# A change to a kernel

A Trainium2 kernel in Tile. Each change is traced through the code before it is run; then its result is given, and at the end why.

## The inputs

From the reference program:

~~~python
kernel_name = 'mk_conv_preact_d2_conv_nchw512_769f76'
~~~

The reference program's inputs, by name, type and shape:

~~~text
x: float32 [2, 512, 64, 64]
L0_conv_dw_w: float32 [512, 1, 3, 3]
L0_conv_dw_b: float32 [512]
L0_conv_ln_g: float32 [512]
L0_conv_ln_b: float32 [512]
L0_conv_off_w: float32 [512, 288]
L0_conv_off_b: float32 [288]
L0_conv_mask_w: float32 [512, 144]
L0_conv_mask_b: float32 [144]
L0_conv_in_w: float32 [512, 512]
L0_conv_in_b: float32 [512]
L0_conv_out_w: float32 [512, 512]
L0_conv_out_b: float32 [512]
L1_conv_Wq: float32 [64, 512]
L1_conv_Wk: float32 [64, 512]
L1_conv_Wv: float32 [512, 512]
L1_conv_align_w: float32 [64]
L1_conv_Wfc: float32 [512, 512]
L1_conv_bfc: float32 [512]
L1_conv_gamma: float32 [512]
L1_conv_beta: float32 [512]
~~~

## The kernel

This version passes the check below. Parts that the changes do not touch are left out, as marked.

~~~python
from collections import deque
from contextlib import ExitStack
import concourse.bass as bass
import concourse.tile as tile
from concourse import mybir
from concourse.masks import make_identity
from concourse._compat import with_exitstack
F32 = mybir.dt.float32
I32 = mybir.dt.int32
AF = mybir.ActivationFunctionType
ALU = mybir.AluOpType
AX = mybir.AxisListType
PSUM = bass.MemoryType.PSUM
DRAM = bass.MemoryType.DRAM
P = 128
NB = 2
C = 512
KB = C // P
H = W = 64
S = H * W
WP = W + 2
NPOS = WP * WP
XPL = 4420
G = 16
CG = C // G
NP = 9
GP = G * NP
CH = 512
NCH = S // CH
ROWS = CH // W
NT = S // P
NQ = NPOS // P
QLAST = NQ * P
CORNERS = (0, 1, WP, WP + 1)
DQ = 64
RND = 12582912.0
EPS = 1e-5
@with_exitstack
def general_path(ctx: ExitStack, tc: tile.TileContext, t_in: dict, out: bass.AP):
# ... lines 40 to 42 left out
    const = ctx.enter_context(tc.tile_pool(name="const", bufs=1))
    dram = ctx.enter_context(tc.tile_pool(name="dram", bufs=1, space=DRAM))
    tables = [dram.tile([NPOS * G, 4 * CG], F32, name=f"table{n}") for n in range(NB)]
    x1_d = [dram.tile([NCH, P, KB, CH], F32, name=f"x1_{n}") for n in range(NB)]
    c0_d = dram.tile([NCH, P, KB, CH], F32, name="c0")
    def load(name, shape, src=None, pool=const):
        t = pool.tile(shape, F32, name=f"{name}_sb")
        nc.sync.dma_start(t, t_in[name] if src is None else src)
        return t
    def load_w(name, cols, pool):
        return load(name, [P, KB, cols], t_in[name].rearrange("(kb p) m -> p kb m", p=P), pool)
    gmat = load("gmat", [P, P])
    ident = const.tile([P, P], F32, name="ident")
    make_identity(nc, ident)
    eps = const.tile([P, 1], F32, name="eps")
    nc.vector.memset(eps, EPS)
    stats2 = [const.tile([P, KB, NCH, 6], F32, name=f"stats2_{n}") for n in range(NB)]
    def group_norm(mv, k, small, psum):
        p1 = psum.tile([P, CH], F32, tag="st", name="gn_p1")
        nc.tensor.matmul(p1[:, : 2 * k], gmat, mv.rearrange("p k s -> p (k s)"), start=True, stop=True)
        gm = small.tile([P, k, 2], F32, name=f"gn_gm{k}")
        nc.vector.tensor_copy(gm.rearrange("p k s -> p (k s)"), p1[:, : 2 * k])
        d = small.tile([P, k], F32, name=f"gn_d{k}")
        nc.vector.tensor_sub(d, mv[:, :, 0], gm[:, :, 0])
        nc.vector.tensor_mul(d, d, d)
        p2 = psum.tile([P, CH], F32, tag="st", name="gn_p2")
        nc.tensor.matmul(p2[:, :k], gmat, d, start=True, stop=True)
        var = small.tile([P, k], F32, name=f"gn_var{k}")
        nc.vector.tensor_add(var, gm[:, :, 1], p2[:, :k])
        nc.scalar.activation(var, var, AF.Sqrt, bias=eps)
        sc = small.tile([P, k], F32, name=f"gn_sc{k}")
        nc.vector.reciprocal(sc, var)
        bi = small.tile([P, k], F32, name=f"gn_bi{k}")
        nc.vector.scalar_tensor_tensor(bi, gm[:, :, 0], -1.0, sc, ALU.mult, ALU.mult)
        return sc, bi
    with ExitStack() as l0:
        wp = l0.enter_context(tc.tile_pool(name="l0w", bufs=1))
        big = l0.enter_context(tc.tile_pool(name="l0big", bufs=4))
        cv = l0.enter_context(tc.tile_pool(name="l0conv", bufs=2))
        gp = l0.enter_context(tc.tile_pool(name="l0gather", bufs=4))
        sm = l0.enter_context(tc.tile_pool(name="l0small", bufs=2))
        ps = l0.enter_context(tc.tile_pool(name="l0ps", bufs=2, space=PSUM))
        xp = wp.tile([P, KB, XPL], F32, name="xp")
        for kb in range(KB):
# ... lines 87 to 104 left out
        ones = wp.tile([P, P], F32, name="ones_c")
        nc.vector.memset(ones, 1.0 / C)
        def build_table(n):
            for kb in range(KB):
                raw = []
                st = sm.tile([P, 8, 6], F32, name="gn_st")
                for h in range(2):
                    t = big.tile([P, S // 2], F32, tag="big", name="xraw")
# ... lines 113 to 116 left out
                mv = sm.tile([P, 1, 2], F32, name="gn_mv")
# ... lines 118 to 128 left out
            if QLAST < NPOS:
                z = sm.tile([(NPOS - QLAST) * G, 4 * CG], F32, name="zeros")
                nc.vector.memset(z, 0.0)
                nc.sync.dma_start(rows[QLAST * G :, :], z)
            for k in range(NQ):
                quad = big.tile([P, G, 4, CG], F32, tag="big", name="quad")
                for j, d in enumerate(CORNERS):
                    pq = ps.tile([P, C], F32, tag="mm", bufs=4, name="pq")
# ... lines 137 to 152 left out
        def features(n, ch):
            a = cv.tile([P, KB, CH], F32, tag="conv", name="conv")
            for kb in range(KB):
                acc = a[:, kb, :].rearrange("p (r c) -> p r c", c=W)
                img = xp[:, kb, :NPOS].rearrange("p (r c) -> p r c", c=WP)
                for tap in range(9):
                    r0 = ch * ROWS + tap // 3
                    src = img[:, r0 : r0 + ROWS, tap % 3 : tap % 3 + W]
                    wt = dw_w[:, kb, tap : tap + 1]
                    if tap == 0:
                        nc.vector.tensor_scalar(acc, src, wt, dw_b[:, kb : kb + 1], ALU.mult, ALU.add)
                    else:
                        nc.vector.scalar_tensor_tensor(acc, src, wt, acc, ALU.mult, ALU.add)
                yield
            def mean_over_c(src):
                p = ps.tile([P, CH], F32, tag="st", name="p_mean")
                for kb in range(KB):
                    nc.tensor.matmul(p, ones, src[:, kb, :], start=(kb == 0), stop=(kb == KB - 1))
                return p
            mu = mean_over_c(a)
            nc.vector.tensor_sub(a, a, mu.unsqueeze(1).to_broadcast([P, KB, CH]))
            f = cv.tile([P, KB, CH], F32, tag="feat", name="feat")
            nc.scalar.activation(f, a, AF.Square)
            yield
            var = mean_over_c(f)
            rstd = sm.tile([P, CH], F32, name="rstd", bufs=1)
            nc.scalar.activation(rstd, var, AF.Sqrt, bias=eps)
            nc.vector.reciprocal(rstd, rstd)
            yield
            nc.vector.tensor_mul(a, a, rstd.unsqueeze(1).to_broadcast([P, KB, CH]))
            for kb in range(KB):
                nc.scalar.activation(
                    f[:, kb, :], a[:, kb, :], AF.Gelu,
                    bias=ln_b[:, kb : kb + 1], scale=ln_g[:, kb : kb + 1],
                )
            feats[n, ch] = f
            yield
        points = {}
        def sampling(n, t):
            f = feats[n, t // 4]
            cols = slice((t % 4) * P, (t % 4 + 1) * P)
            po = ps.tile([P, C], F32, tag="mm", bufs=4, name="po")
# ... lines 195 to 198 left out
            xy = sm.tile([P, 2 * GP], F32, name="xy")
# ... lines 200 to 203 left out
            m = sm.tile([P, G, NP], F32, name="m")
# ... lines 205 to 207 left out
            r = sm.tile([P, 2 * GP], F32, name="r")
# ... lines 209 to 211 left out
            pos = sm.tile([P, GP], F32, name="pos", bufs=1)
            nc.vector.scalar_tensor_tensor(pos, r[:, GP:], float(WP), r[:, :GP], ALU.mult, ALU.add)
            idx = sm.tile([P, GP], I32, name="idx")
            nc.vector.scalar_tensor_tensor(idx, pos, float(G), gidx, ALU.mult, ALU.add)
            yield
            sx = sm.tile([P, G], F32, name="sx")
# ... lines 218 to 224 left out
            wt = sm.tile([P, GP, 4], F32, name="wt")
            lo = sm.tile([P, GP], F32, name="lo", bufs=1)
            hi = sm.tile([P, GP], F32, name="hi", bufs=1)
# ... lines 228 to 236 left out
        def step(queue):
            while queue:
                try:
                    next(queue[0])
                    return
                except StopIteration:
                    queue.popleft()
        def drain(queue):
            while queue:
                step(queue)
# ... lines 247 to 250 left out
        for n in range(NB):
            for t in range(NT):
                ch, sub = divmod(t, 4)
                if sub == 0:
                    res = big.tile([P, KB, CH], F32, tag="big", name="res")
                    nc.sync.dma_start(res, x_v[n, :, :, ch * CH : (ch + 1) * CH])
                    dT = big.tile([P, KB, CH], F32, tag="big", name="dT")
# ... lines 258 to 265 left out
                acc = sm.tile([P, G, CG], F32, name="acc")
                for g in range(G):
                    v = gp.tile([P, NP, 4 * CG], F32, name="v")
# ... lines 269 to 282 left out
                pt = ps.tile([P, KB, P], F32, tag="tr", name="p_tr")
# ... lines 284 to 286 left out
                if sub == 3:
                    for cb in range(KB):
                        py = ps.tile([P, C], F32, tag="mm", bufs=4, name="py")
# ... lines 290 to 304 left out
    with ExitStack() as l1:
        xc = l1.enter_context(tc.tile_pool(name="xc", bufs=10))
        bnp = l1.enter_context(tc.tile_pool(name="bnp", bufs=1))
        gamma = load("L1_conv_gamma", [P, KB], None, bnp)
        beta = load("L1_conv_beta", [P, KB], None, bnp)
        bst = bnp.tile([P, KB, NB * NCH, 6], F32, name="bst")
        last = []
        with ExitStack() as at:
            aw = at.enter_context(tc.tile_pool(name="l1w", bufs=1))
            kv = at.enter_context(tc.tile_pool(name="l1kv", bufs=1))
            wk2 = at.enter_context(tc.tile_pool(name="l1work", bufs=2))
            ps = at.enter_context(tc.tile_pool(name="l1ps", bufs=2, space=PSUM))
# ... lines 317 to 321 left out
            ones = aw.tile([P, P], F32, name="ones_k")
            nc.vector.memset(ones, 1.0)
            nmz = aw.tile([P, 4, DQ + 1], F32, name="nmz")
            nc.vector.memset(nmz, 0.0)
            wv = xc.tile([P, KB, C], F32, tag="xc", name="wv")
            nc.sync.dma_start(wv, t_in["L1_conv_Wv"].rearrange("(kb p) m -> p kb m", p=P))
            wc = aw.tile([P, KB, C], F32, name="wc")
            for cb in range(KB):
                pw = ps.tile([P, C], F32, tag="mm", name="pw")
# ... lines 331 to 336 left out
            for n in range(NB):
                mv = wk2.tile([P, KB, 2], F32, name="mv2")
# ... lines 339 to 341 left out
                kT = kv.tile([DQ + 1, S], F32, name="kT")
                nc.vector.memset(kT[DQ : DQ + 1, :], 1.0)
                vt = kv.tile([P, S // P, C], F32, name="vt")
                xs = []
                for ch in range(NCH):
                    xt = xc.tile([P, KB, CH], F32, tag="xc", name="xt")
# ... lines 348 to 354 left out
                    pk = ps.tile([P, CH], F32, tag="mm", name="pk")
# ... lines 356 to 360 left out
                    for sub in range(4):
                        pv = ps.tile([P, C], F32, tag="av", bufs=4, name="pv")
# ... lines 363 to 368 left out
                def queries(qb):
                    pq = ps.tile([P, CH], F32, tag="mm", name="pq")
# ... lines 371 to 374 left out
                    q = wk2.tile([DQ + 1, CH], F32, name="q")
                    nc.scalar.activation(q[:DQ, :], pq[:DQ, :], AF.Tanh)
                    nc.vector.tensor_scalar(q[:DQ, :], q[:DQ, :], al, None, ALU.mult)
                    mx = wk2.tile([P, 4, NCH], F32, name="mx")
                    for qi in range(4):
                        for j in range(NCH):
                            pm = ps.tile([P, CH], F32, tag="mm", name="pm")
# ... lines 382 to 387 left out
                    pn = ps.tile([P, CH], F32, tag="mm", name="pn")
# ... lines 389 to 393 left out
                for qb in range(NCH):
                    qn = queries(qb + 1) if qb + 1 < NCH else None
                    av = [ps.tile([P, CH], F32, tag="av", bufs=4, name=f"av{cb}") for cb in range(KB)]
                    tot = wk2.tile([P, CH], F32, name="tot", bufs=1)
                    def probs(kt):
                        pS = ps.tile([P, CH], F32, tag="st", name="pS")
                        nc.tensor.matmul(pS, kT[:, kt * P : (kt + 1) * P], q, start=True, stop=True)
                        e = wk2.tile([P, CH], F32, name="e", bufs=3)
                        nc.scalar.activation(e, pS, AF.Exp)
                        if kt == 0:
                            nc.vector.tensor_copy(tot, e)
                        else:
                            nc.vector.tensor_add(tot, tot, e)
                        return e
# ... lines 408 to 416 left out
                    pr = ps.tile([P, CH], F32, tag="mm", name="pr")
                    nc.tensor.matmul(pr, ones, tot, start=True, stop=True)
                    rin = wk2.tile([P, CH], F32, name="rin", bufs=1)
                    nc.vector.reciprocal(rin, pr)
                    ct = xc.tile([P, KB, CH], F32, tag="xc", name="ct")
                    for cb in range(KB):
                        nc.vector.tensor_mul(ct[:, cb, :], av[cb], rin)
                        pf = ps.tile([P, CH], F32, tag="mm", name="pf")
# ... lines 425 to 438 left out
        fin = l1.enter_context(tc.tile_pool(name="fin", bufs=4))
        bmv = bnp.tile([P, KB, 2], F32, name="bmv")
        for kb in range(KB):
            nc.vector.bn_aggr(bmv[:, kb, :], bst[:, kb, :, :].rearrange("p a b -> p (a b)"))
        bsc = bnp.tile([P, KB], F32, name="bsc")
# ... lines 444 to 446 left out
        bsh = bnp.tile([P, KB], F32, name="bsh")
        nc.vector.tensor_mul(bsh, bmv[:, :, 0], bsc)
        nc.vector.tensor_sub(bsh, beta, bsh)
        for n in reversed(range(NB)):
            for ch in range(NCH):
                xr = fin.tile([P, KB, CH], F32, name="xr")
                nc.sync.dma_start(xr, x1_d[n][ch])
                if n + 1 < NB:
                    ct = fin.tile([P, KB, CH], F32, name="cr")
# ... lines 456 to 465 left out
WIN = W + 4
PR, PC = 4, 8
SY, SX = PR + 4, PC + 4
SN = SY * SX
PX = W // PC
SEL0 = (PR - 1) * SX + PC - 1
NW = 25
NSEQ = NB * NCH
SUM_MAX = 1e20
SCORE_MAX = 40.0
@with_exitstack
def kernel_body(ctx: ExitStack, tc: tile.TileContext, t_in: dict, out: bass.AP):
    nc = tc.nc
    keep = ctx.enter_context(tc.tile_pool(name="keep", bufs=1))
    far = keep.tile([P, NSEQ], F32, name="far")
    sums = keep.tile([P, 2, 4 * G], F32, name="sums")
    nc.vector.memset(sums, 0.0)
    al = keep.tile([DQ, 2], F32, name="al_f")
# ... lines 484 to 487 left out
    with tc.tile_pool(name="flag", bufs=1) as fp, tc.tile_pool(name="flagps", bufs=1, space=PSUM) as fps:
        ident = fp.tile([P, P], F32, name="ident_f")
        make_identity(nc, ident)
        om1 = fp.tile([P, 1], F32, name="om1")
        nc.vector.tensor_reduce(om1, far, AX.X, ALU.max)
        nc.vector.tensor_scalar(om1, om1, 0.0, 2.0, ALU.is_gt, ALU.mult)
        sm1 = fp.tile([P, 1], F32, name="sm1")
# ... lines 495 to 497 left out
        pt = fps.tile([1, P], F32, name="pt_f")
        nc.tensor.transpose(pt, om1, ident)
        om2 = fp.tile([1, 1], F32, name="om2")
        nc.vector.tensor_reduce(om2, pt, AX.X, ALU.max)
        pa = fps.tile([1, 1], F32, name="pa_f")
        nc.tensor.matmul(pa, al[:, 1:2], al[:, 0:1], start=True, stop=True)
        nc.vector.tensor_max(om2, om2, pa)
        beyond = keep.tile([1, 1], I32, name="beyond")
# ... lines 506 to 511 left out
def window_path(ctx: ExitStack, tc: tile.TileContext, t_in: dict, out: bass.AP, far: bass.AP, sums: bass.AP):
# ... lines 513 to 515 left out
    const = ctx.enter_context(tc.tile_pool(name="wconst", bufs=1))
    dram = ctx.enter_context(tc.tile_pool(name="wdram", bufs=1, space=DRAM))
    x1_d = [dram.tile([NCH, P, KB, CH], F32, name=f"wx1_{n}") for n in range(NB)]
    c0_d = dram.tile([NCH, P, KB, CH], F32, name="wc0")
    wc_d = dram.tile([P, KB, C], F32, name="wvfc")
    v_d = [[dram.tile([P, 7, C // 2], F32, name=f"wv{n}_{k}") for k in range(S // P // 2)] for n in range(NB)]
    def load(name, shape, src=None, pool=const, **kw):
        t = pool.tile(shape, F32, name=f"{name}_sb", **kw)
        nc.sync.dma_start(t, t_in[name] if src is None else src)
        return t
    def load_w(name, cols, pool, **kw):
        return load(name, [P, KB, cols], t_in[name].rearrange("(kb p) m -> p kb m", p=P), pool, **kw)
    gmat = load("gmat", [P, P])
    ident = const.tile([P, P], F32, name="ident")
    make_identity(nc, ident)
    eps = const.tile([P, 1], F32, name="eps")
    nc.vector.memset(eps, EPS)
    stats2 = [const.tile([P, KB, NCH, 6], F32, name=f"stats2_{n}") for n in range(NB)]
    norm0 = []
    early = const.tile([P, 2, CH], F32, name="early")
    wkq = early.rearrange("p a q -> p (a q)")[:, : KB * 3 * DQ].rearrange("p (kb k d) -> p kb k d", kb=KB, k=3)
    al = const.tile([P, 1], F32, name="al2")
    def group_norm_steps(mv, k, small, psum, result):
        p1 = psum.tile([P, CH], F32, tag="mm", name="gn_p1")
        nc.tensor.matmul(p1[:, : 2 * k], gmat, mv.rearrange("p k s -> p (k s)"), start=True, stop=True)
        yield
        gm = small.tile([P, k, 2], F32, name=f"gn_gm{k}")
        nc.vector.tensor_copy(gm.rearrange("p k s -> p (k s)"), p1[:, : 2 * k])
        d = small.tile([P, k], F32, name=f"gn_d{k}")
# ... lines 545 to 547 left out
        p2 = psum.tile([P, CH], F32, tag="mm", name="gn_p2")
        nc.tensor.matmul(p2[:, :k], gmat, d, start=True, stop=True)
        yield
        var = small.tile([P, k], F32, name=f"gn_var{k}")
# ... lines 552 to 554 left out
        sc = small.tile([P, k], F32, name=f"gn_sc{k}")
        nc.vector.reciprocal(sc, var)
        bi = small.tile([P, k], F32, name=f"gn_bi{k}")
        nc.vector.scalar_tensor_tensor(bi, gm[:, :, 0], -1.0, sc, ALU.mult, ALU.mult)
        result += [sc, bi]
    def group_norm(mv, k, small, psum):
        result = []
        for _ in group_norm_steps(mv, k, small, psum, result):
            pass
        return result
    with ExitStack() as l0:
        wp = l0.enter_context(tc.tile_pool(name="w0w", bufs=1))
        io = l0.enter_context(tc.tile_pool(name="w0io", bufs=1))
        cv = l0.enter_context(tc.tile_pool(name="w0conv", bufs=1))
        sm = l0.enter_context(tc.tile_pool(name="w0small", bufs=1))
        ps = l0.enter_context(tc.tile_pool(name="w0ps", bufs=4, space=PSUM))
        xt_d = [dram.tile([WIN, WIN, C], F32, name=f"xt_{n}") for n in range(NB)]
        xn = wp.tile([P, KB, ROWS + 2, W], F32, name="xn")
        in_w = wp.tile([P, KB, C], F32, name="in_w")
        bt = wp.tile([P, G, 2 * PX, PR * PC], F32, name="bt")
        awT = wp.tile([P, G, P], F32, name="awT")
        img = [bt.rearrange("p g q d -> p (g q d)")[:, h * S : (h + 1) * S] for h in range(2)]
        img += [
            io.tile([P, PX, C], F32, tag="patch", name=f"img{h}", bufs=2).rearrange("p q c -> p (q c)") for h in range(2)
        ]
        for kb in range(KB):
            for h in range(2):
                eng = nc.sync if h else nc.scalar
                eng.dma_start(img[kb][:, h * (S // 2) : (h + 1) * (S // 2)], x_v[0, :, kb, h * (S // 2) : (h + 1) * (S // 2)])
        nc.sync.dma_start(in_w, t_in["L0_conv_in_w"].rearrange("(kb p) m -> p kb m", p=P))
        in_b = load("L0_conv_in_b", [P, KB], t_in["L0_conv_in_b"].rearrange("(kb p) -> p kb", p=P), wp)
        dw_w = load("L0_conv_dw_w", [P, KB, 9], None, wp)
        dw_b = load("L0_conv_dw_b", [P, KB], None, wp)
        ln_g = load("L0_conv_ln_g", [P, KB], None, wp)
        ln_b = load("L0_conv_ln_b", [P, KB], None, wp)
        om_w = wp.tile([P, KB, 3, NP, G], F32, name="om_w_pg")
        om_b = wp.tile([P, 3, NP, G], F32, name="om_b_pg")
        om_w0 = cv.tile([P, KB, 3 * GP], F32, tag="feat", name="om_w_sb")
        nc.sync.dma_start(om_w0, t_in["om_w"].rearrange("(kb p) m -> p kb m", p=P))
        om_b0 = cv.tile([P, 3 * GP], F32, tag="dT", name="om_b_sb", bufs=2)
        nc.sync.dma_start(om_b0, t_in["om_b"].partition_broadcast(P))
        for kb in range(KB):
            nc.gpsimd.tensor_copy(om_w[:, kb], om_w0[:, kb].rearrange("p (a g k) -> p a k g", a=3, k=NP))
# ... lines 598 to 600 left out
        ones = wp.tile([P, P], F32, name="ones_c")
        nc.vector.memset(ones, 1.0 / C)
        id32 = wp.tile([P, 32], F32, name="id32")
# ... lines 604 to 606 left out
        sel = wp.tile([P, SEL0 + SN], F32, name="sel")
# ... lines 608 to 612 left out
        edge = io.tile([P, C], F32, tag="res", name="edge", bufs=4)
        nc.sync.dma_start(edge, t_in["L0_conv_in_b"].partition_broadcast(P))
        nc.vector.tensor_scalar(edge, edge, -1.0, None, ALU.mult)
        for n in range(NB):
            for e in (0, 1, WIN - 2, WIN - 1):
                nc.sync.dma_start(xt_d[n][e], edge[:WIN, :])
                nc.sync.dma_start(xt_d[n][2 : H + 2, e, :], edge[:H, :])
        gn = {}
        def image_stats(n):
            mv = sm.tile([P, KB, 2], F32, name="gn_mv")
            room = [early[:, 0], early[:, 1], io.tile([P, CH], F32, name="xraw")] if n else []
            pieces, ahead = deque((kb, h) for kb in range(KB) for h in range(NCH)), deque()
            for kb in range(KB):
                st = sm.tile([P, NCH, 6], F32, name="gn_st")
                for h in range(NCH):
                    if n == 0:
                        t = img[kb][:, h * CH : (h + 1) * CH]
                    else:
                        while len(ahead) < 3 and pieces:
                            k2, h2 = pieces.popleft()
                            ahead.append(room[len(pieces) % 3])
                            nc.scalar.dma_start(ahead[-1], x_v[n, :, k2, h2 * CH : (h2 + 1) * CH])
                        t = ahead.popleft()
                    nc.vector.bn_stats(st[:, h, :], t)
                    yield
                nc.vector.bn_aggr(mv[:, kb, :], st.rearrange("p a b -> p (a b)"))
            yield
            result = []
            yield from group_norm_steps(mv, KB, sm, ps, result)
            sc, bi = result
            gn[n] = [sm.tile([P, KB], F32, name=f"gn_{k}{n}") for k in ("scale", "bias")]
            nc.vector.tensor_copy(gn[n][0], sc)
            nc.vector.tensor_copy(gn[n][1], bi)
        def project(i):
            n, ch = divmod(i, NCH)
            sc, bi = gn[n]
            lo, hi = max(ch * ROWS - 1, 0), min(ch * ROWS + ROWS + 1, H)
            r0 = lo - (ch * ROWS - 1)
            raws = deque()
            def read(kb):
                if i == 0:
                    raws.append(img[kb][:, lo * W : hi * W].rearrange("p (r c) -> p r c", c=W))
                else:
                    t = io.tile([P, ROWS + 2, W], F32, name="raw", bufs=3)
                    nc.sync.dma_start(t[:, : hi - lo, :].rearrange("p r c -> p (r c)"), x_v[n, :, kb, lo * W : hi * W])
                    raws.append(t[:, : hi - lo, :])
            for kb in range(3):
                read(kb)
            yield
            if ch == 0:
                nc.gpsimd.memset(xn[:, :, 0, :], 0.0)
            if ch == NCH - 1:
                nc.gpsimd.memset(xn[:, :, ROWS + 1, :], 0.0)
            for kb in range(KB):
                nc.scalar.activation(
                    xn[:, kb, r0 : r0 + hi - lo, :], raws.popleft(),
                    AF.Identity, bias=bi[:, kb : kb + 1], scale=sc[:, kb : kb + 1],
                )
                if kb + 3 < KB:
                    read(kb + 3)
                yield
            for t in range(ROWS // 2):
                pq = ps.tile([P, C], F32, tag="mm", name="pq")
                for kb in range(KB):
                    nc.tensor.matmul(
                        pq, xn[:, kb, 1 + 2 * t : 3 + 2 * t, :].rearrange("p r c -> p (r c)"), in_w[:, kb, :],
                        start=(kb == 0), stop=(kb == KB - 1),
                    )
                yield
                xj = io.tile([P, C], F32, name="xj", bufs=2)
                nc.scalar.copy(xj, pq)
                for r in range(2):
                    nc.sync.dma_start(xt_d[n][2 + ch * ROWS + 2 * t + r, 2 : W + 2, :], xj[r * W : (r + 1) * W, :])
                yield
        feats = {}
        def features(i):
            a = cv.tile([P, KB, CH], F32, tag="conv", name="conv")
            def tap_of(kb, tap):
                dy, dx = tap // 3, tap % 3 - 1
                acc = a[:, kb, :].rearrange("p (r c) -> p r c", c=W)
                src = xn[:, kb, dy : dy + ROWS, max(dx, 0) : W + min(dx, 0)]
                return acc[:, :, max(-dx, 0) : W + min(-dx, 0)], src, dw_w[:, kb, tap : tap + 1]
            for kb in range(KB):
                dst, src, wt = tap_of(kb, 1)
                nc.scalar.activation(dst, src, AF.Identity, bias=dw_b[:, kb : kb + 1], scale=wt)
            yield
            for kb in range(KB):
                for tap in (0, 2, 3, 4, 5, 6, 7, 8):
                    dst, src, wt = tap_of(kb, tap)
                    nc.vector.scalar_tensor_tensor(dst, src, wt, dst, ALU.mult, ALU.add)
                    if tap < 8:
                        yield
                if kb == 1:
                    tot = sm.tile([P, CH], F32, tag="tot", name="tot")
                    nc.gpsimd.tensor_add(tot, a[:, 0, :], a[:, 1, :])
                elif kb > 1:
                    nc.gpsimd.tensor_add(tot, tot, a[:, kb, :])
                yield
            def mean_over_c(tot):
                p = ps.tile([P, CH], F32, tag="mm", name="p_mean")
                nc.tensor.matmul(p, ones, tot, start=True, stop=True)
                return p
            mu = mean_over_c(tot)
            yield
            nc.vector.tensor_sub(a, a, mu.unsqueeze(1).to_broadcast([P, KB, CH]))
            f = cv.tile([P, KB, CH], F32, tag="feat", name="feat")
            for kb in range(KB):
                nc.scalar.activation(f[:, kb, :], a[:, kb, :], AF.Square)
                if kb == 1:
                    sq = sm.tile([P, CH], F32, tag="tot", name="sq")
                    nc.gpsimd.tensor_add(sq, f[:, 0, :], f[:, 1, :])
                elif kb > 1:
                    nc.gpsimd.tensor_add(sq, sq, f[:, kb, :])
            yield
            var = mean_over_c(sq)
            rstd = sm.tile([P, CH], F32, tag="tot", name="rstd")
            nc.scalar.activation(rstd, var, AF.Sqrt, bias=eps)
            yield
            nc.vector.reciprocal(rstd, rstd)
            nc.vector.tensor_mul(a, a, rstd.unsqueeze(1).to_broadcast([P, KB, CH]))
            yield
            for kb in range(KB):
                nc.scalar.activation(
                    f[:, kb, :].rearrange("p (c q) -> p c q", c=PC), a[:, kb, :].rearrange("p (q c) -> p c q", c=PC),
                    AF.Gelu, bias=ln_b[:, kb : kb + 1], scale=ln_g[:, kb : kb + 1],
                )
                if kb % 2:
                    feats[i] = f
                    yield
        def weights(i):
            f = feats.pop(i)
            o = sm.tile([P, 3, NP, 4 * G], F32, name="o")
            aw = sm.tile([P, 5, 5, 4 * G], F32, name="aw")
            nc.gpsimd.memset(aw.rearrange("p y x q -> p (y x q)"), 0.0)
            for t in range(4):
                po = ps.tile([P, CH], F32, tag="mm", name="po")
# ... lines 749 to 762 left out
            tx = sm.tile([P, 2, 3, NP, 4 * G], F32, tag="tx", name="tx")
# ... lines 764 to 772 left out
            sx = sm.tile([P, 4 * G], F32, name="sx")
            nc.vector.tensor_reduce(sx, m.rearrange("p k q -> p q k"), AX.X, ALU.add)
            rs = sm.tile([P, 4 * G], F32, name="rs")
# ... lines 776 to 780 left out
            my = sm.tile([P, 3, NP, 4 * G], F32, name="my")
# ... lines 782 to 785 left out
            for k in (4, 0, 1, 2, 3, 5, 6, 7, 8):
                kx, ky = divmod(k, 3)
                dst = aw[:, ky : ky + 3, kx : kx + 3, :]
                pk = dst if k == 4 else sm.tile([P, 3, 3, 4 * G], F32, tag="pk", name="pk")
# ... lines 790 to 796 left out
            at = sm.tile([P, G, 4, 32], F32, tag="tx", name="at")
# ... lines 798 to 801 left out
            for b in range(4):
                pt = ps.tile([P, 4, P], F32, tag="mm", name="p_tr")
# ... lines 804 to 808 left out
        def fetch(i, s):
            if i >= NSEQ:
                return
            n, ch = divmod(i, NCH)
            t = io.tile([P, PX, C], F32, name="patch", bufs=2)
            for p in range(PX):
                nc.sync.dma_start(
                    t[:SN, p, :], xt_d[n][ch * ROWS + PR * s : ch * ROWS + PR * s + SY, PC * p : PC * p + SX, :]
                )
            patches[i, s] = t
        def sample(i):
            n, ch = divmod(i, NCH)
            at = [awT[32 * t : 32 * t + NW].rearrange("w g (c s r p) -> w c r g s p", c=2, s=2, r=PR) for t in range(4)]
            for d0 in range(0, PR * PC, 4):
                pb = ps.tile([P, 4, 2 * PX * G], F32, tag="big", bufs=2, name="pb")
# ... lines 824 to 833 left out
            def read(cb):
                res[cb] = io.tile([P, CH], F32, name="res", bufs=4)
                nc.sync.dma_start(res[cb], x_v[n, :, cb, ch * CH : (ch + 1) * CH])
            dT = cv.tile([P, KB, CH], F32, tag="dT", name="dT", bufs=2)
            for s in range(2):
                xp = patches.pop((i, s))
                for cb in range(KB):
                    pa = ps.tile([P, PX, 4, PR * PC], F32, tag="big", bufs=2, name="pa")
# ... lines 842 to 858 left out
            for cb in range(KB):
                py = ps.tile([P, CH], F32, tag="mm", name="py")
# ... lines 861 to 869 left out
                yield
        def run(*generators):
            for gen in generators:
                for _ in gen:
                    pass
        class Chain:
            def __init__(self, stage, i):
                self.steps = stage(i) if 0 <= i < NSEQ else iter(())
            def __call__(self, steps=1):
                for _ in range(steps):
                    next(self.steps, None)
            def rest(self):
                for _ in self.steps:
                    pass
        def period(y, v, m, w, f, g, p, more):
            p()
            y()
            v(4)
            more()
            f(4)
            more()
            y()
            for taps in (9, 7, 6, 6):
                m(2)
                w()
                f(taps)
                w()
                if taps in (7, 9):
                    more()
            w()
            m()
            w()
            m()
            f()
            y()
            f()
            m()
            p()
            w(2)
            y(2)
            w()
            m()
            p()
            f()
            w(2)
            p()
            y(2)
            more()
            f()
            y()
            m()
            p()
            for k, steps in enumerate((1, 2, 2, 2)):
                p()
                w(steps)
                if k == 0:
                    f()
                p()
                if k == 2:
                    more()
                if k < 3:
                    m()
                if k == 0:
                    f()
                if k == 2:
                    g()
            w()
        def next_to_last(y, v, m, w):
            y()
            w(8)
            v(4)
            for steps, tiles in ((1, 2), (1, 2), (2, 2), (1, 1)):
                m(2)
                w(steps)
                y(tiles)
            for _ in range(4):
                m(2)
                w(2)
            w(2)
        def image_norm(n):
            mv = const.tile([P, KB, 2], F32, name=f"mv2_{n}")
            for k in range(KB):
                nc.vector.bn_aggr(mv[:, k, :], stats2[n][:, k, :, :].rearrange("p a b -> p (a b)"))
            yield
            yield from group_norm_steps(mv, KB, const, ps, norm0)
        def last_period(y, v, m, _):
# ... lines 956 to 958 left out
            for steps in (2, 2, 2, 1):
                m(2)
                y(steps)
                next(norm, None)
            for _ in range(8):
                m()
                next(norm, None)
            for _ in norm:
                pass
        def value_weights():
            wv, wf = [cv.tile([P, KB, C], F32, tag="dT", name=name, bufs=2) for name in ("wv", "wf")]
            nc.sync.dma_start(wv, t_in["L1_conv_Wv"].rearrange("(kb p) m -> p kb m", p=P))
            nc.sync.dma_start(wf, t_in["wfcT"].rearrange("(kb p) m -> p kb m", p=P))
            for cb in range(KB):
                pw = ps.tile([P, C], F32, tag="mm", name="pw")
                for kb in range(KB):
                    nc.tensor.matmul(
                        pw, wv[:, kb, cb * P : (cb + 1) * P], wf[:, kb, :], start=(kb == 0), stop=(kb == KB - 1)
                    )
                t = io.tile([P, C], F32, tag="res", name="wc_part", bufs=4)
                nc.scalar.copy(t, pw)
                nc.sync.dma_start(wc_d[:, cb, :], t)
                yield
        def output_bias():
            pb = ps.tile([P, C], F32, tag="mm", name="p_bias")
            for cb in range(KB):
                for kb in range(KB):
                    nc.tensor.matmul(
                        pb[:, cb : cb + 1], out_w[:, kb, cb * P : (cb + 1) * P], in_b[:, kb : kb + 1],
                        start=(kb == 0), stop=(kb == KB - 1),
                    )
            nc.vector.tensor_add(out_b, out_b, pb[:, :KB])
            yield
        run(image_stats(0), project(0), value_weights(), features(0), project(1))
        v = Chain(weights, 0)
        v(23)
        run(features(1), project(2), output_bias())
        fetch(0, 0)
        fetch(0, 1)
        later, y, f = image_stats(1), Chain(sample, NSEQ), Chain(features, 2)
        with tc.manual_schedule():
            f()
            for i in range(NSEQ):
                if i == NCH - 3:
                    run(later)
                    for k, name in enumerate(("wkT", "wqT", "wkT")):
                        nc.sync.dma_start(wkq[:, :, k, :], t_in[name].rearrange("(kb p) m -> p kb m", p=P))
                    for h in range(2):
                        nc.sync.dma_start(al[h * DQ : (h + 1) * DQ, :], t_in["L1_conv_align_w"])
                w, m, g = Chain(weights, i + 1), Chain(sample, i), Chain(features, i + 3)
                if i + 2 >= NSEQ:
                    (next_to_last if i + 1 < NSEQ else last_period)(y, v, m, w)
                    y, v = m, w
                    continue
                period(y, v, m, w, f, g, Chain(project, i + 3), lambda: next(later, None))
                y, v, f = m, w, g
            y.rest()
    with ExitStack() as l1, tc.manual_schedule():
        cp = l1.enter_context(tc.tile_pool(name="w1c", bufs=NCH, reuse_waits="tile"))
        bnp = l1.enter_context(tc.tile_pool(name="w1bnp", bufs=1))
        bst = bnp.tile([P, KB, NB * NCH, 6], F32, name="bst")
        last, res = [], []
        HC = C // 2
        HQ = CH // 2
        NPAIR = S // P // 2
        with ExitStack() as at, ExitStack() as inner:
            aw = at.enter_context(tc.tile_pool(name="w1w", bufs=1))
            wk = at.enter_context(tc.tile_pool(name="w1work", bufs=2))
            iw = l1.enter_context(tc.tile_pool(name="w1in", bufs=1, side="right", reuse_waits="tile"))
            vw = inner.enter_context(tc.tile_pool(name="w1v", bufs=3, side="right"))
            vv = inner.enter_context(tc.tile_pool(name="w1vv", bufs=3, side="right"))
            ps = at.enter_context(tc.tile_pool(name="w1ps", bufs=1, space=PSUM))
            def bank(i, name):
                return ps.tile([P, CH], F32, tag=f"A{i}", name=name)
            class Bank:
                def tile(self, shape, dtype, tag, name):
                    return ps.tile(shape, dtype, tag="A5", name=name)
            pixels = {}
            ones = iw.tile([P, P], F32, name="ones_k")
            nc.vector.memset(ones, 1.0)
            def chunk(n, ch, queue):
                t = cp.tile([P, KB, CH], F32, tag="c", name="xt")
                queue.dma_start(t, x1_d[n][ch])
                return t
            def load_pixels(n, i):
                pair = [chunk(n, 2 * i + h, nc.scalar if n or i == 0 else nc.sync) for h in range(2)]
                return pair, [cp.tile([P, 2, 2, CH], F32, tag="c", name=name) for name in ("xsa", "xsb")]
            def sum_pixels(engine, pair, sums):
                (a1, a2), (sa, sb) = [x.rearrange("p (j r) q -> p j r q", j=2) for x in pair], sums
                engine.tensor_add(sa[:, 0], a2[:, 0], a2[:, 1])
                engine.tensor_sub(sa[:, 1], sa[:, 0], a1[:, 0])
                engine.tensor_sub(sb[:, 0], a1[:, 0], a2[:, 0])
                engine.tensor_sub(sb[:, 1], a1[:, 1], sa[:, 1])
            def value_output():
                t = wk.tile([P, KB, C], F32, tag="x", name="wc", bufs=1)
                nc.sync.dma_start(t, wc_d)
                return t
            def sum_value_output(wc):
                t = wk.tile([P, 2, 4, HC], F32, tag="tx", name="wcs", bufs=1)
                b = wc.rearrange("p (j r) (l c) -> p j r l c", j=2, l=2)
                nc.vector.tensor_sub(t[:, :, 0, :], b[:, 0, :, 1, :], b[:, 0, :, 0, :])
                nc.vector.tensor_sub(t[:, :, 1, :], b[:, 1, :, 1, :], t[:, :, 0, :])
                nc.vector.tensor_sub(t[:, :, 2, :], b[:, 1, :, 1, :], b[:, 0, :, 1, :])
                nc.vector.tensor_sub(t[:, :, 3, :], t[:, :, 1, :], b[:, 1, :, 0, :])
                return t
            def normalize(t, sc, bi):
                for kb in range(KB):
                    nc.scalar.activation(
                        t[:, kb, :], t[:, kb, :], AF.Identity, bias=bi[:, kb : kb + 1], scale=sc[:, kb : kb + 1]
                    )
# ... lines 1069 to 1071 left out
            def second_norm():
                mv = bnp.tile([P, KB, 2], F32, name="mv2")
                for k in range(KB):
                    nc.vector.bn_aggr(mv[:, k, :], stats2[1][:, k, :, :].rearrange("p a b -> p (a b)"))
                yield
                yield from group_norm_steps(mv, KB, bnp, Bank(), norms[1])
            norms = [norm0, []]
            later = second_norm()
            w7 = aw.tile([P, 2, 7, HC], F32, name="w7")
# ... lines 1081 to 1087 left out
            kq = iw.tile([P, NCH, CH], F32, name="kq")
            qs, tots, made, vs, v7s = {}, {}, {}, {}, {}
            def queries(qb):
                rows = slice(DQ * (1 - qb % 2), DQ * (2 - qb % 2))
                nc.vector.tensor_scalar(kq[rows, qb, :], kq[rows, qb, :], al[rows], None, ALU.mult)
                q = vw.tile([P, CH], F32, name="q", bufs=2)
                for h in range(2):
                    nc.vector.tensor_copy(q[h * DQ : (h + 1) * DQ, :], kq[rows, qb, :])
                qs[qb] = q
            def produce(qb, kp):
                pS = ps.tile([P, 2, CH], F32, tag="st", name="pS")
# ... lines 1099 to 1103 left out
                e = vw.tile([P, 4, HQ], F32, name="e")
                nc.scalar.activation(e.rearrange("p a q -> p (a q)"), pS.rearrange("p h q -> p (h q)"), AF.Exp)
                tt = vw.tile([P, 3, HQ], F32, name="tt")
                t3 = wk.tile([P, HQ], F32, name="t3", bufs=NPAIR + 2)
# ... lines 1108 to 1112 left out
                if kp == 0:
                    tots[qb] = vw.tile([P, CH], F32, name="tot", bufs=2)
# ... lines 1115 to 1119 left out
            def operands(b, tt):
                return (b(0), b(2), tt[:, 0, :], tt[:, 1, :], b(3), tt[:, 2, :])
            def values(n, i, t):
# ... lines 1123 to 1136 left out
                v = vv.tile([P, 7, HC], F32, name="v")
                u = vw.tile([P, 4, HQ], F32, tag="e", name="u")
# ... lines 1139 to 1150 left out
                nc.sync.dma_start(v_d[n][4 * i + t], v)
            def output_weights(wf):
                nc.scalar.copy(w7[:, :, 0, :], wf[0][:, :, 0, :])
                nc.scalar.copy(w7[:, :, 1, :], wf[1][:, :, 0, :])
                nc.scalar.copy(w7[:, :, 5, :], wf[1][:, :, 1, :])
                nc.vector.tensor_sub(w7[:, :, 6, :], wf[0][:, :, 0, :], wf[0][:, :, 1, :])
                nc.vector.tensor_add(w7[:, :, 3, :], wf[0][:, :, 1, :], wf[1][:, :, 1, :])
                nc.vector.tensor_sub(w7[:, :, 2, :], w7[:, :, 3, :], w7[:, :, 0, :])
                nc.vector.tensor_sub(w7[:, :, 4, :], w7[:, :, 1, :], w7[:, :, 2, :])
            def load_values(n, kp, queue=nc.sync):
                v = vv.tile([P, 7, HC], F32, name="v")
                queue.dma_start(v[:, :6, :], v_d[n][kp][:, :6, :])
                return v
            def load_seventh(n, kp):
                v = wk.tile([P, HC], F32, name="v7", bufs=13)
                nc.sync.dma_start(v, v_d[n][kp][:, 6, :])
                return v
            for n in range(NB):
# ... lines 1169 to 1171 left out
                for j in range(2 if n == 0 else 0):
                    wf.append(vv.tile([P, 7, HC], F32, name="v")[:, :4, :].rearrange("p (r i) c -> p r i c", r=2))
# ... lines 1174 to 1177 left out
                for i in range(NCH // 2):
# ... lines 1179 to 1181 left out
                    pk = ps.tile([P, 2, CH], F32, tag="st", name="pk")
# ... lines 1183 to 1206 left out
                for qb in range(NCH):
                    acc = {}
                    for kp in range(NPAIR + 2):
                        if kp + 2 < NPAIR:
                            produce(qb, kp + 2)
                        if kp == NPAIR - 1:
                            pr = ps.tile([P, 2, CH], F32, tag="st", name="pr")[:, 0, :]
# ... lines 1214 to 1216 left out
                            tx = wk.tile([P, 2, 4, HQ], F32, tag="tx", name="tx", bufs=1)
# ... lines 1218 to 1221 left out
                            rin = wk.tile([P, CH], F32, name="rin", bufs=1)
# ... lines 1223 to 1226 left out
                        if kp == 2:
                            xq = wk.tile([P, KB, CH], F32, tag="x", name="xq", bufs=1)
# ... lines 1229 to 1258 left out
                    ct = cp.tile([P, KB, CH], F32, tag="c", name="ct")
                    u = wk.tile([P, 2, 2, HQ], F32, tag="u", name="u", bufs=1)
# ... lines 1261 to 1267 left out
                    if n + 1 == NB and qb + 1 == NCH:
                        inner.close()
                        rp = l1.enter_context(tc.tile_pool(name="w1res", bufs=NCH - 2, side="right", reuse_waits="tile"))
                        for ch in range(2, NCH):
                            res.append(rp.tile([P, KB, CH], F32, tag="xr", name="xr"))
# ... lines 1273 to 1303 left out
                    def finish_chunk(qb=qb, ct=ct, p7=p7, rin=rin):
                        t = wk.tile([P, 2, 2, HQ], F32, tag="u", name="t7", bufs=1)
# ... lines 1306 to 1328 left out
        fin = l1.enter_context(tc.tile_pool(name="w1fin", bufs=3, reuse_waits="tile"))
        def fetch(ch):
            tiles = []
            for k, src in enumerate((c0_d, x1_d[0])):
                pool, tag = (fin, f"r{k}") if ch < 3 else ((cp, "c"), (rp, "xr"))[k]
                tiles.append(pool.tile([P, KB, CH], F32, tag=tag, name=f"r{k}"))
                nc.sync.dma_start(tiles[k], src[ch])
            return tiles
        ready = [fetch(ch) for ch in range(3)]
        bmv = bnp.tile([P, KB, 2], F32, name="bmv")
        for kb in range(KB):
            nc.vector.bn_aggr(bmv[:, kb, :], bst[:, kb, :, :].rearrange("p a b -> p (a b)"))
        bsc = bnp.tile([P, KB], F32, name="bsc")
# ... lines 1342 to 1344 left out
        bsh = bnp.tile([P, KB], F32, name="bsh")
# ... lines 1346 to 1383 left out
def kernel(**inputs):
# ... lines 1385 to 1388 left out
    for name, a in _arrays(inputs).items():
        arrays[f"in_{name}"] = a
        aps[name] = nc.dram_tensor(f"in_{name}", a.shape, mybir.dt.from_np(a.dtype), kind="ExternalInput").ap()
    out = nc.dram_tensor("out_0", (NB, C, H, W), F32, kind="ExternalOutput").ap()
# ... lines 1393 to 1397 left out
~~~

## The check

Each version is built for the chip and then run in the instruction-level simulator with its race detector on. The run must end, and the outputs must be finite and agree with the reference within bounds. A version can fail by a data race, a semaphore race, a deadlock, NaN or inf, wrong values, a read of memory that it has not written, or a refusal by the build. The simulator fills memory that was never written with NaN and refuses most reads of bytes that still belong to an earlier tile. Tile gives a tile its slot at its first write; tiles of one tag take their slots in the order in which the code first writes them, while other ready work may be reordered; a deadlock over slots is found when the kernel is built.

## Change 1, to the kernel above

~~~diff
--- before.py
+++ after.py
@@ -598,6 +598,11 @@
         nc.gpsimd.tensor_copy(om_b, om_b0.rearrange("p (a g k) -> p a k g", a=3, k=NP))
         out_w = load_w("L0_conv_out_w", C, wp)
         out_b = load("L0_conv_out_b", [P, KB], None, wp)
+        wv = cv.tile([P, KB, C], F32, tag="dT", name="wv", bufs=2)
+        nc.sync.dma_start(wv, t_in["L1_conv_Wv"].rearrange("(kb p) m -> p kb m", p=P))
+        wf = [io.tile([P, C], F32, tag="res", name="wf", bufs=4) for _ in range(KB)]
+        for kb in range(KB):
+            nc.sync.dma_start(wf[kb], t_in["wfcT"][kb * P : (kb + 1) * P, :])
         ones = wp.tile([P, P], F32, name="ones_c")
         nc.vector.memset(ones, 1.0 / C)
         id32 = wp.tile([P, 32], F32, name="id32")
@@ -610,13 +615,14 @@
             sel[:, SEL0 : SEL0 + 5 * SX].rearrange("p (y x) -> p y x", x=SX)[:, :, :5],
             id32[:, :NW].rearrange("p (y x) -> p y x", x=5),
         )
-        edge = io.tile([P, C], F32, tag="res", name="edge", bufs=4)
+        edge = io.tile([P, ROWS + 2, W], F32, name="raw", bufs=3).rearrange("p r c -> p (r c)")[:, :C]
         nc.sync.dma_start(edge, t_in["L0_conv_in_b"].partition_broadcast(P))
         nc.vector.tensor_scalar(edge, edge, -1.0, None, ALU.mult)
-        for n in range(NB):
-            for e in (0, 1, WIN - 2, WIN - 1):
-                nc.sync.dma_start(xt_d[n][e], edge[:WIN, :])
-                nc.sync.dma_start(xt_d[n][2 : H + 2, e, :], edge[:H, :])
+        def border():
+            for n in range(NB):
+                for e in (0, 1, WIN - 2, WIN - 1):
+                    nc.sync.dma_start(xt_d[n][e], edge[:WIN, :])
+                    nc.sync.dma_start(xt_d[n][2 : H + 2, e, :], edge[:H, :])
         gn = {}
         def image_stats(n):
             mv = sm.tile([P, KB, 2], F32, name="gn_mv")
@@ -650,7 +656,7 @@
             r0 = lo - (ch * ROWS - 1)
             raws = deque()
             def read(kb):
-                if i == 0:
+                if i < 3:
                     raws.append(img[kb][:, lo * W : hi * W].rearrange("p (r c) -> p r c", c=W))
                 else:
                     t = io.tile([P, ROWS + 2, W], F32, name="raw", bufs=3)
@@ -686,7 +692,7 @@
                 yield
         feats = {}
         def features(i):
-            a = cv.tile([P, KB, CH], F32, tag="conv", name="conv")
+            a = cv.tile([P, KB, CH], F32, tag="dT", name="conv", bufs=2) if i == 1 else cv.tile([P, KB, CH], F32, tag="conv", name="conv")
             def tap_of(kb, tap):
                 dy, dx = tap // 3, tap % 3 - 1
                 acc = a[:, kb, :].rearrange("p (r c) -> p r c", c=W)
@@ -695,7 +701,8 @@
             for kb in range(KB):
                 dst, src, wt = tap_of(kb, 1)
                 nc.scalar.activation(dst, src, AF.Identity, bias=dw_b[:, kb : kb + 1], scale=wt)
-            yield
+                if i < 2 or kb == KB - 1:
+                    yield
             for kb in range(KB):
                 for tap in (0, 2, 3, 4, 5, 6, 7, 8):
                     dst, src, wt = tap_of(kb, tap)
@@ -703,7 +710,10 @@
                     if tap < 8:
                         yield
                 if kb == 1:
-                    tot = sm.tile([P, CH], F32, tag="tot", name="tot")
+                    if i == 1:
+                        tot = io.tile([P, ROWS + 2, W], F32, name="raw", bufs=3).rearrange("p r c -> p (r c)")[:, :CH]
+                    else:
+                        tot = sm.tile([P, CH], F32, tag="tot", name="tot")
                     nc.gpsimd.tensor_add(tot, a[:, 0, :], a[:, 1, :])
                 elif kb > 1:
                     nc.gpsimd.tensor_add(tot, tot, a[:, kb, :])
@@ -966,16 +976,13 @@
             for _ in norm:
                 pass
         def value_weights():
-            wv, wf = [cv.tile([P, KB, C], F32, tag="dT", name=name, bufs=2) for name in ("wv", "wf")]
-            nc.sync.dma_start(wv, t_in["L1_conv_Wv"].rearrange("(kb p) m -> p kb m", p=P))
-            nc.sync.dma_start(wf, t_in["wfcT"].rearrange("(kb p) m -> p kb m", p=P))
             for cb in range(KB):
                 pw = ps.tile([P, C], F32, tag="mm", name="pw")
                 for kb in range(KB):
                     nc.tensor.matmul(
-                        pw, wv[:, kb, cb * P : (cb + 1) * P], wf[:, kb, :], start=(kb == 0), stop=(kb == KB - 1)
+                        pw, wv[:, kb, cb * P : (cb + 1) * P], wf[kb], start=(kb == 0), stop=(kb == KB - 1)
                     )
-                t = io.tile([P, C], F32, tag="res", name="wc_part", bufs=4)
+                t = io.tile([P, C], F32, tag="xj", name="wc_part", bufs=2)
                 nc.scalar.copy(t, pw)
                 nc.sync.dma_start(wc_d[:, cb, :], t)
                 yield
@@ -989,15 +996,69 @@
                     )
             nc.vector.tensor_add(out_b, out_b, pb[:, :KB])
             yield
-        run(image_stats(0), project(0), value_weights(), features(0), project(1))
-        v = Chain(weights, 0)
-        v(23)
-        run(features(1), project(2), output_bias())
-        fetch(0, 0)
-        fetch(0, 1)
+        run(image_stats(0))
         later, y, f = image_stats(1), Chain(sample, NSEQ), Chain(features, 2)
+        def more():
+            next(later, None)
         with tc.manual_schedule():
+            p0, p1, p2 = [Chain(project, i) for i in range(3)]
+            f0, f1, v, products = Chain(features, 0), Chain(features, 1), Chain(weights, 0), value_weights()
+            p0()
+            for kb in range(KB):
+                p0()
+                f0()
+            for t in range(4):
+                p0(2)
+                f0(8)
+            border()
+            p1(3)
+            f1()
+            next(products)
+            p1()
+            f1(2)
+            next(products)
+            p1()
+            f1()
+            f1(6)
+            f0(2)
+            p1(4)
+            f1(12)
+            f0()
+            p1(2)
+            f0()
+            p1()
+            f0(2)
+            p1()
+            f1(14)
+            next(products)
+            p2(5)
             f()
+            for t in range(4):
+                v()
+                more()
+                more()
+                v()
+            fetch(0, 0)
+            fetch(0, 1)
+            f1()
+            v()
+            f1()
+            v()
+            p2(2)
+            v(2)
+            p2(2)
+            v()
+            f1()
+            v(3)
+            p2(2)
+            f1()
+            p2()
+            f1(2)
+            p2()
+            v(6)
+            next(products)
+            run(output_bias())
+            v()
             for i in range(NSEQ):
                 if i == NCH - 3:
                     run(later)
@@ -1010,7 +1071,7 @@
                     (next_to_last if i + 1 < NSEQ else last_period)(y, v, m, w)
                     y, v = m, w
                     continue
-                period(y, v, m, w, f, g, Chain(project, i + 3), lambda: next(later, None))
+                period(y, v, m, w, f, g, Chain(project, i + 3), more)
                 y, v, f = m, w, g
             y.rest()
     with ExitStack() as l1, tc.manual_schedule():
~~~

### Trace

1. Hunks in order.
 - Hunk 1: `wv` goes to cv tag "dT"; four `wf` [128,512] tiles go to io tag "res".
 - Hunk 2: `edge` moves from "res" to "raw", and its stores move into `border()`.
 - Hunk 3: `project` reads `img` for i < 3.
 - Hunk 4: features(1) takes its `a` from "dT".
 - Hunk 5: tap 1 yields per kb for i < 2.
 - Hunk 6: features(1)'s `tot` moves to "raw".
 - Hunk 7: `value_weights` uses the preloaded weights, and `wc_part` moves to "xj".
 - Hunks 8 and 9: the prologue is interleaved under `manual_schedule`, and `more` pulls image_stats(1) early.

2. Step totals per generator. `project` has 1 + 4 + 8 = 13 yields. features(0) and features(1) have 4 + 32 + 6 = 42; features(2) has 1 + 32 + 6 = 39. The prologue gives p0 1+4+8 = 13, p1 3+1+1+4+2+1+1 = 13 and p2 5+2+2+2+1+1 = 13. f0 gets 4+32+2+1+1+2 = 42; f1 gets 1+2+1+6+12+14 = 36, then 1+1+1+1+2, so 42. v gets 8+1+1+2+1+3+6+1 = 23, equal to the removed `v(23)`. `products` is advanced four times for four yields. All counts close.

3. Is `xn`, a single tile, overwritten while still wanted? p0 and 36 steps of f0 come before `p1(3)`. Step 36 of f0 holds tap 8 of kb 3, so f0 has no read of `xn` left, and p0's matmuls are all issued. p1's steps 2 and 3 write kb 0 and 1; `f1()` reads kb 0; `p1()` writes kb 2; `f1(2)` reads kb 1 and 2; `p1()` writes kb 3; `f1()` reads kb 3. Each read follows its write in code order, so the tracked dependency is the right one. p2's activations follow f1's step 36 and p1's step 13. The single `f()` for features(2) comes after `p2(5)`, when all four blocks are written.

4. Are the `img` bytes intact for projects 1 and 2? `img[0..1]` lie in `bt`; its later writer would be `sample`, first stepped in the main loop (partly left out). `img[2..3]` hold both "patch" slots, and `fetch(0, 0)` takes one. At `p2(5)` the first step reads kb 0 to 2, and the next four emit the activations, with `read(3)` after kb 0. All reads of `img` therefore precede the fetches, and both slots can be released. Rows 7:17 and 15:25 lie inside the whole image that was loaded.

5. Does `fetch` read `xt_d` bytes already written? For (0,0) the rows are 0:8, for (0,1) rows 4:12. `border()` wrote rows 0, 1 and the side columns; p0 wrote rows 2 to 9 and p1 rows 10 to 17, its step 13 included. All of it is before the fetches in code order.

6. Tag "dT", two slots, first writes in order: `om_b0`, `wv`, features(1)'s `conv`, then the sample tiles. The third waits for the GpSimd copy out of `om_b0`, already issued. Sample(0)'s `dT` comes after the fourth `next(products)` and f1's step 42, so both holders are finished.

7. Tag "conv" has one slot. features(2) writes it at `f()`; f0 reached step 42 earlier, so its final Gelu read is issued.
 Tag "tot" has one slot. f0's `tot`, `sq`, `rstd` are each read before the next is written: step 37 mean, step 38 `sq`, step 39 `rstd`, step 40 product. f1's `tot` is created in step 20, while f0's is still live, but it sits in "raw"; f1's `sq` comes after f0 ends. No slot is awaited against code order.

8. Tag "raw" has three slots of 640 floats, enough for the 512 taken by `edge` and `tot`. Projects 0 to 2 allocate none. project(3) asks for three in its first step in period 0, after `border()` has read `edge` and step 37 has read `tot`.
 "res": four `wf` tiles, last read by the fourth product, before sample(0)'s `read`. "xj": each `wc_part` is copied and stored within one step. No tag gains a slot or a larger tile, so space does not grow.

9. Tag "feat" is the sharpest question: f1's step 38 squares into the single slot holding feats[0], read by weights(0). Nine v steps precede it. The inner lines of `weights` are left out; `period` itself lets ten w steps pass before its Square, and `next_to_last` starts with `w(8)`. The prologue's two v calls for each of four t fit two steps per tile, which would put the last `po` matmul by step 8. No printed line contradicts this, though none proves it.

10. PSUM tag "mm" has four slots. In the prologue pq is mostly consumed by paired steps; single `p1()` or `p2()` calls leave one pq live across Gelu or `rstd` work. `products` copies `pw` in the same step. f1's step 37 leaves one mean live across one v step. At most about two or three tiles are live, so no later PE write needs a release that comes after it.

11. Does pulling `later` forward by eight move the group norm into a period? Six `more` calls per period plus eight give 32 after period 3. In period 4, calls 1 to 4 are step 33, the p1 matmul, the copy into `gm` with `d`, and the p2 matmul; calls 5 and 6 are the Sqrt and the end. Between calls 2 and 3 run `y()`, `m(2)`, `w()`, `f(9)`, `w()`: at most one `py` and one `po` of "mm" beside gn_p1. Between 4 and 5 it is one `po`, then at most one `p_mean` and one `py`, beside gn_p2. Four slots suffice. gn[1] is ready before project(8) at i = 5, and `run(later)` on an exhausted generator does nothing. wkq overwrites `early` only after that.

12. Operands: `wf[kb]` is [128,512] fp32 in SBUF, as the moving operand; its rows kb*128 onward match the former `wf[:, kb, :]`. `wv` and `wf` are closed over and used before l1 rebinds `wf`. GpSimd's new `tot` is SBUF, never PSUM, which the Trainium skill's PSUM page forbids to that engine.

13. Forecast: the bookkeeping is complete, with each slot's last read emitted before its next first write. The riskiest new access is the Square into "feat" after nine v steps, closed by the eight paired v calls only as far as the printed pacing shows. Second is the patch fetch over `img`, closed by `p2(5)`. A pass is expected.

Verdict before the run: it passes the check (chance of passing: 87 in 100).

### Result

The version passed the check.

## Why change 1 passed

A near version deadlocked:

~~~text
DeadlockException: Deadlock detected!
Tile rstd_436 (needed by I-437, InstActivation from kernel.py::736) is waiting for a slot of tag 'tot' of pool 'w0small' (bufs=1); all of that tag's slots are held by tot_430.
If the tiles on a line above must be live at the same time, raise bufs= for their tag or give some of them another tag.
  line 1451, in kernel: with tile.TileContext(nc) as tc:
~~~

From that version to this one:

~~~diff
--- before.py
+++ after.py
@@ -711,5 +711,8 @@
                         yield
                 if kb == 1:
-                    tot = sm.tile([P, CH], F32, tag="tot", name="tot")
+                    if i == 1:
+                        tot = io.tile([P, ROWS + 2, W], F32, name="raw", bufs=3).rearrange("p r c -> p (r c)")[:, :CH]
+                    else:
+                        tot = sm.tile([P, CH], F32, tag="tot", name="tot")
                     nc.gpsimd.tensor_add(tot, a[:, 0, :], a[:, 1, :])
                 elif kb > 1:
~~~

The easiest place to break was the one-slot tag "tot" of `sm`. The prologue runs f0 to 38 steps with `f0(2)`, so f0's `sq` is the holder. Then `f1(12)` takes f1 from 10 to 22 steps, and step 20 writes f1's `tot`. Only afterwards does `f0()` reach step 39, which reads `sq` and writes f0's `rstd`.

In the near version f1's `tot` shared that tag, giving the order `sq`, f1 `tot`, f0 `rstd`. The message shows this: `rstd_436`, needed by the Activation I-437, waits while `tot_430` holds the slot. The message does not name the rest of the cycle. Likely it is this: the mean that frees `tot_430` is f1's step 37, behind work that needs the ScalarE, which is stuck at that Activation.

The line that prevents it is `tot = io.tile([P, ROWS + 2, W], F32, name="raw", bufs=3)...` under `if i == 1`. "raw" then holds only `edge` and this `tot` in three slots until project(3), and both have been read by then. f1's own `sq` and `rstd` come after f0's 42 steps. The rule is the one the message states: tiles live together need more bufs or another tag.

On a chip. No chip run of this version is shown, and a pass in the simulator leaves that open.

The trace in hindsight. The forecast was right. Step 7 decided it: f1's `tot` "sits in "raw"", so f0's "tot" sequence is not interrupted. One detail there is false: "while f0's is still live". `f0(2)` precedes `f1(12)`, so f0's step 37 mean has already been issued; the live tile is f0's `sq`, and f0's `rstd` is still to come, which is the tile the message names. The step totals of 13, 42, 39 and 23, the nine v steps and the 32 `later` steps recount correctly. Step 10 is loose in one detail: the single calls that leave a `pq` live are step 12 of p1 and of p2, and each spans only Gelu steps 41 and 42, not the `rstd` work. Step 9 rested on the left-out inside of `weights`, and steps 4 and 11 partly on left-out lines of `sample`, `weights` and `group_norm_steps`. The pass settles, in the simulator, the doubt over "feat" and the patch fetch over `img`.

To carry over. When two instances of a generator are interleaved under a manual schedule, list the first writes to each one-slot tag across both instances, and check that no tile of one falls between two tiles of the other while its own last read comes later.
